# A change to a kernel

A Trainium2 kernel in raw Bass. Each change is traced through the code before it is run; then its result is given, and at the end why.

## The inputs

From the reference program:

~~~python
kernel_name = 'mk_seq_preln_d1_jaxref_r8_e99c20'
~~~

The reference program's inputs, by name, type and shape:

~~~text
L0_attn_hidden_size: float32 [2, 1024, 512]
L0_attn_Wq_c: float32 [192, 512]
L0_attn_bq_c: float32 [192]
L0_attn_Wq_up: float32 [6144, 192]
L0_attn_bq_up: float32 [6144]
L0_attn_Wkv_c: float32 [128, 512]
L0_attn_bkv_c: float32 [128]
L0_attn_Wkv_up: float32 [8192, 64]
L0_attn_bkv_up: float32 [8192]
L0_attn_Wo: float32 [512, 128]
L0_attn_bo: float32 [512]
L0_ffn_k0: bool [512, 512]
L0_ffn_s0: float32 []
L0_ffn_k1: bool [512, 512]
L0_ffn_s1: float32 []
L0_ffn_k2: bool [512, 512]
L0_ffn_s2: float32 []
~~~

## The kernel

This version passes the check below. Parts that the changes do not touch are left out, as marked.

~~~python
from contextlib import ExitStack
import numpy as np
import concourse.bass as bass
# ... lines 4 to 10 stand in the diff
ds = bass.ds
P = 128
NH = 32
NOPE, ROPE, VH = 128, 64, 128
QHEAD = NOPE + ROPE
QL, KVL = 192, 64
QB = QL - P
HID = 512
KT = HID // P
BATCH, SEQ = 2, 1024
TOK = BATCH * SEQ
TT = TOK // P
BLK = 512
NB = TOK // BLK
UN = BLK // P
KEYT = SEQ // P
NG = NB * NH
EPS = 1e-5
SCALE = float(1.0 / np.sqrt(QHEAD))
EXC = round(HID * 0.8)
INH = float(np.float32(-0.8 / (1.0 - 0.8)))
R_WK = QL
R_BK = R_WK + KVL
R_BQ = R_BK + 1
# ... lines 35 to 40 stand in the diff
    with ExitStack() as ctx:
        sb = lambda n, s, d=F32: ctx.enter_context(nc.sbuf_tensor(n, s, d))
        ps = lambda n: ctx.enter_context(nc.psum_tensor(n, [P, 512], F32))
        sem = lambda n: ctx.enter_context(nc.semaphore(n))
        raw = [sb(f"raw{i}", [P, HG, R_N]) for i in range(2)]
        full = sb("w_full", [P, HG, 2, P])
        split = [sb(f"w_split{i}", [P, HG, 3, P], F32R) for i in range(2)]
        wcA, wcB, bqk, bqr = (sb(n, [P, NH]) for n in ("wcA", "wcB", "bqk", "bqr"))
        wcAH, wcAL, wcBHL = (sb(n, [P, NH], F32R) for n in ("wcAH", "wcAL", "wcBHL"))
        scales = sb("scales", [P, HG, 2, ROPE])
        x_all = sb("x_all", [P, TT, HID])
        xn, xnH, xnL = keep["x0"], keep["w0"], sb("xnL", [P, KT, BLK], F32R)
# ... lines 53 to 59 stand in the diff
        kvf, qaf, qbf = sb("kvf", [P, BLK]), sb("qaf", [P, BLK]), sb("qbf", [P, BLK])
        psA, psB, psC = ps("psA"), ps("psB"), ps("psC")
        psT = [ps("psT0"), ps("psT1")]
        psN = ps("psN")
        psE, psF = ps("psE"), ps("psF")
        raw_in = [sem(f"raw_in{i}") for i in range(2)]
        split_out = [sem(f"split_out{i}") for i in range(2)]
        x_half = sem("x_half")
        bias_in, w_in, x_in, absorbed, emptied, rope_done, half_done, split_done, const = (
            sem(n) for n in ("bias_in", "w_in", "x_in", "absorbed", "emptied", "rope_done", "half_done", "split_done", "const"))
        stats, std_done, rstd_done, xn_ready, xn_used, xnH_ready, xnL_ready, wlH_ready, wlL_ready = (
            sem(n) for n in ("stats_p", "std_done", "rstd_done", "xn_ready", "xn_used", "xnH_ready", "xnL_ready",
# ... lines 72 to 79 stand in the diff
        vB = psF[:, 0:HG * W].rearrange("p (h c) -> p h c", c=W)
        ident = keep["ident"]
        block = ctx.enter_context(nc.Block())
        def turns(eng, head, turn):
            head(0)
            with eng.Fori(0, NB - 1) as n:
                turn(n, n + 1)
            turn(NB - 1, None)
        @block.gpsimd
        def _(pool):
            for free in (emptied, proj_out, latent_low, n_out, split_done, xn_used, xnL_ready, xnL_ready, *split_out):
                pool.sem_inc(free, 1)
            nc.gpsimd.memset(ident[:], 0.0).then_inc(const, 1)
            nc.gpsimd.memset(ones[:], 1.0).then_inc(const, 1)
# ... lines 94 to 96 left out
            nc.gpsimd.affine_select(out=ident[:], in_=ident[:], compare_op=ALU.not_equal, fill=1.0, base=0,
                                    pattern=[[-1, P]], channel_multiplier=1).then_inc(const, 1)
            pool.wait_ge(wlH_ready, 1)
            nc.gpsimd.tensor_tensor(wlL[:], wl[:], f32(wlH[:]), ALU.subtract).then_inc(wlL_ready, 1)
            def scale_rope(n, i):
                pool.wait_ge(raw_in[i], 16 * n + 16)
                pool.wait_ge(split_done, 2 * n + i + 1)
                nc.gpsimd.tensor_tensor(full[:, :, :, KVL:P], raw[i][:, :, R_QR:R_N].rearrange("p h (s c) -> p h s c", s=2),
                                        scales[:], ALU.mult).then_inc(rope_done, 1)
            def low_latents(n, which):
                tok = ds(n * BLK, BLK)
                for j in which:
                    src, rows, part = ((kvf, P, "kvT"), (qaf, P, "qa"), (qbf, P, "qb"))[j]
                    pool.wait_ge(proj_out, 3 * n + j + 2)
                    nc.gpsimd.tensor_tensor(keep[part + "L"][0:rows, tok], src[0:rows, :], f32(keep[part + "H"][0:rows, tok]),
                                            ALU.subtract).then_inc(latent_low, 1)
# ... lines 113 to 121 left out
        def _(sp):
            def load(g, i):
                sp.dma_start(raw[i][:], dram["raw"][g].rearrange("p (h c) -> p h c", h=HG)).then_inc(raw_in[i], 16)
            def load_x(n):
                sp.wait_ge(x_in, 16 * n)
                sp.dma_start(x_all[:, UN * n:UN * (n + 1), :],
                             dram["x"][n * BLK:(n + 1) * BLK, :].rearrange("(t p) d -> p t d", p=P)).then_inc(x_in, 16)
# ... lines 129 to 131 left out
            for half, loaded in enumerate((x_half, x_in)):
                sp.dma_start(x_all[:, 2 * half:2 * half + 2, :],
                             dram["x"][2 * half * P:2 * (half + 1) * P, :].rearrange("(t p) d -> p t d", p=P)).then_inc(loaded, 16)
            sp.dma_start(wl[:], dram["wlT"].rearrange("(k p) c -> p k c", p=P)).then_inc(w_in, 16)
            sp.dma_start(pb[:], dram["pb"]).then_inc(w_in, 16)
# ... lines 137 to 157 left out
        def _(pe):
            mm = nc.tensor.matmul
            def turned(n, tiles):
                for t in tiles:
                    pe.wait_ge(xnL_ready, UN * n + t + 1)
                    pe.wait_ge(xn_ready, UN * n + t + 1)
                    for k in range(KT):
                        last = nc.tensor.transpose(psT[t % 2][:, k * P:(k + 1) * P], xn[:, t, k * P:(k + 1) * P], ident[:])
                    last.then_inc(xn_used, 1)
            def project(n, which):
# ... lines 168 to 170 left out
                for j in which:
                    out, c = (psA, psB, psC)[j], slice(j * P, (j + 1) * P)
                    for k in range(KT):
                        mm(out[:], wlH[:, k, c], xnH[:, k, :], start=(k == 0), stop=False)
                        mm(out[:], wlH[:, k, c], xnL[:, k, :], start=False, stop=False)
                        last = mm(out[:], wlL[:, k, c], xnH[:, k, :], start=False, stop=(k == KT - 1))
                    last.then_inc(proj_done, 1)
            def absorb(n, i):
                pe.wait_ge(raw_in[i], 16 * n + 16)
                pe.wait_ge(emptied, 2 * n + i + 1)
                for h in range(HG):
                    right = raw[i][:, h, R_WK:R_WK + W]
                    mm(vA[:, h, :], raw[i][:, h, 0:P], right, start=True, stop=True)
                    last = mm(vB[:, h, :], raw[i][:, h, P:R_BK], right, start=True, stop=True)
                last.then_inc(absorbed, 1)
# ... lines 186 to 196 stand in the diff
                    project(n, (0,))
                    absorb(n, 0)
                    project(n, (1,))
                    absorb(n, 1)
                    project(n, (2,))
# ... lines 202 to 205 left out
                pe.wait_ge(n_out, n + 1)
# ... lines 207 to 213 left out
            pe.wait_ge(wc_ready, 1)
            mm(psA[0:NH, 0:1], bqk[:], ones[:], start=True, stop=True).then_inc(bsum_done, 1)
            banks = (psT[0], psT[1], psE, psF)
            for n in range(NB):
                tok, out = slice(n * BLK, (n + 1) * BLK), banks[n][0:NH, :]
                pe.wait_ge(latent_low, 3 * n + 4)
                mm(out, wcAH[:], keep["qaH"][:, tok], start=True, stop=False)
                mm(out, wcAH[:], keep["qaL"][:, tok], start=False, stop=False)
                mm(out, wcAL[:], keep["qaH"][:, tok], start=False, stop=False)
                mm(out, wcBHL[:], keep["qbH"][:, tok], start=False, stop=False)
                mm(out, wcBHL[:], keep["qbL"][:, tok], start=False, stop=True).then_inc(cT_done, 1)
            for n in range(NB):
                pe.wait_ge(cT_out, n + 1)
                for t in range(UN * n, UN * (n + 1)):
                    last = nc.tensor.transpose(psA[:, t * NH:(t + 1) * NH], cT[:, t * P:(t + 1) * P], ident[0:NH, 0:NH])
            last.then_inc(c_done, 1)
        @block.scalar
        def _(act):
            def deviation(n):
                act.wait_ge(stats, 2 * UN * n + 2 * UN)
                nc.scalar.activation(std[:], mv[:, :, 1], ACT.Sqrt, bias=eps[:]).then_inc(std_done, 1)
            def read_turned(n, tiles):
                for t in tiles:
                    act.wait_ge(xn_used, UN * n + t + 2)
                    nc.scalar.activation(xnH[:, :, t * P:(t + 1) * P], psT[t % 2][:].rearrange("p (k c) -> p k c", k=KT),
                                         ACT.Copy).then_inc(xnH_ready, 1)
            def read_absorbed(n, i):
# ... lines 241 to 243 left out
                heads = ds(g * HG, HG)
                nc.scalar.activation(full[:, :, 0, 0:KVL], vA[:, :, 0:KVL], ACT.Copy, scale=SCALE)
                nc.scalar.activation(full[0:QB, :, 1, 0:KVL], vB[0:QB, :, 0:KVL], ACT.Copy, scale=SCALE)
                nc.scalar.activation(wcA[:, heads], vA[:, :, KVL], ACT.Copy, scale=SCALE)
                nc.scalar.activation(wcB[0:QB, heads], vB[0:QB, :, KVL], ACT.Copy, scale=SCALE)
                nc.scalar.activation(keep["beff"][0:KVL, heads], vB[QB:P, :, KVL + 1], ACT.Copy,
                                     scale=SCALE).then_inc(emptied, 1)
            def head(n):
                act.wait_ge(const, 4)
# ... lines 253 to 258 stand in the diff
                for j in which:
                    out, src, hi = ((kvf, psA, "kvTH"), (qaf, psB, "qaH"), (qbf, psC, "qbH"))[j]
                    act.wait_ge(proj_done, 3 * n + j + 1)
                    nc.scalar.activation(out[:], src[:], ACT.Identity, bias=pb[:, j:j + 1])
                    nc.scalar.activation(keep[hi][:, tok], src[:], ACT.Identity, bias=pb[:, j:j + 1]).then_inc(proj_out, 1)
            def turn(n, nxt):
                if nxt is not None:
                    deviation(nxt)
                act.wait_ge(n_out, n + 1)
# ... lines 268 to 281 left out
            act.wait_ge(bsum_done, 1)
            nc.scalar.activation(bsum[0:NH, :], psA[0:NH, 0:1], ACT.Copy).then_inc(bsum_out, 1)
            act.wait_ge(bsum_out, 1)
            for n, out in enumerate((psT[0], psT[1], psE, psF)):
                act.wait_ge(cT_done, n + 1)
                nc.scalar.activation(cT[:, n * BLK:(n + 1) * BLK], out[0:NH, :], ACT.Identity,
                                     bias=bsum[0:NH, :]).then_inc(cT_out, 1)
        @block.vector
        def _(dve):
            v = nc.vector
            def norm(n):
# ... lines 293 to 304 left out
                v.reciprocal(rstd[:], std[:]).then_inc(rstd_done, 1)
                dve.wait_ge(rstd_done, n + 1)
                dve.wait_ge(xn_used, UN * n + 1)
                for t in range(UN):
                    v.tensor_scalar(xn[:, t, :], rows(t), mv[:, t, 0:1], rstd[:, t:t + 1],
                                    ALU.subtract, ALU.mult).then_inc(xn_ready, 1)
            def low_turned(n, tiles):
                for t in tiles:
                    dve.wait_ge(xnH_ready, UN * n + t + 1)
                    at = (slice(None), slice(None), slice(t * P, (t + 1) * P))
                    v.tensor_tensor(xnL[at], psT[t % 2][:].rearrange("p (k c) -> p k c", k=KT), f32(xnH[at]),
                                    ALU.subtract).then_inc(xnL_ready, 1)
            def split_absorbed(n, i):
                g = 2 * n + i
                heads = ds(g * HG, HG)
                dve.wait_ge(raw_in[i], 16 * n + 16)
                v.scalar_tensor_tensor(out=bqk[:, heads], in0=raw[i][:, :, R_BK], scalar=SCALE,
                                       in1=raw[i][:, :, R_BQ], op0=ALU.mult, op1=ALU.mult)
# ... lines 323 to 325 left out
                high, low = split[i][:, :, 0, :], split[i][:, :, 1, :]
                v.tensor_copy(high, full[:, :, 0, :]).then_inc(half_done, 1)
                v.tensor_copy(split[i][0:QB, :, 2, :], full[0:QB, :, 1, :]).then_inc(half_done, 1)
                dve.wait_ge(half_done, 2 * g + 1)
                v.tensor_tensor(low, full[:, :, 0, :], f32(high), ALU.subtract)
# ... lines 331 to 339 stand in the diff
                if nxt is not None:
                    low_turned(nxt, (0, 1))
                split_absorbed(n, 0)
                if nxt is not None:
                    low_turned(nxt, (2, 3))
                split_absorbed(n, 1)
                if nxt is None:
                    dve.wait_ge(emptied, groups + 1)
                    v.tensor_copy(wcAH[:], wcA[:]).then_inc(wc_high, 1)
                    v.tensor_copy(wcBHL[0:QB, :], wcB[0:QB, :]).then_inc(wc_high, 1)
                    dve.wait_ge(wc_high, 2)
                    v.tensor_tensor(wcAL[:], wcA[:], f32(wcAH[:]), ALU.subtract)
                    v.tensor_tensor(wcBHL[QB:P, :], wcB[0:QB, :], f32(wcBHL[0:QB, :]), ALU.subtract).then_inc(wc_ready, 1)
                dve.wait_ge(n_done, n + 1)
                four = psN[:, 0:UN * KVL].rearrange("p (u c) -> p u c", u=UN)
# ... lines 355 to 367 stand in the diff
            return 1
        if g == NG or (g == NG - 1 and k > 6):
            return 9 * g + k - 3
    return 9 * g + k - 2
def bank(g, k, par):
    return event(g, k) % 2 if isinstance(g, int) else (par + k) % 2
def attention(nc, dram, keep):
    with ExitStack() as ctx:
        sb = lambda n, s, d=F32: ctx.enter_context(nc.sbuf_tensor(n, s, d))
        sem = lambda n: ctx.enter_context(nc.semaphore(n))
        weff, weff_in = keep["weff"], keep["weff_in"]
        wv = [sb(f"wv{i}", [P, VH]) for i in range(2)]
        wvH = [sb(f"wvH{i}", [P, VH], F32R) for i in range(2)]
        wvHL = [sb(f"wvHL{i}", [P, VH], F32R) for i in range(2)]
        qeH = [sb(f"qeH{i}", [P, BLK], F32R) for i in range(2)]
# ... lines 383 to 389 stand in the diff
        bv, ones = sb("bv", [NH, VH]), sb("ones_row", [NH, BLK])
        unit = sb("unit_tile", [P, VH])
        S = ctx.enter_context(nc.psum_tensor("S", [P, 2, SEQ], F32))
        X = ctx.enter_context(nc.psum_tensor("X", [P, 2, BLK], F32))
        O = ctx.enter_context(nc.psum_tensor("O", [P, BLK], F32))
        V = ctx.enter_context(nc.psum_tensor("V", [P, BLK], F32))
        wv_in = [sem(f"wv_in{i}") for i in range(2)]
        row_in = [sem(f"row_in{i}") for i in range(2)]
        names = ("bv_in", "ones_set", "scores_ready", "max_ready", "shift_ready", "probs_ready", "x_filled",
# ... lines 399 to 401 left out
        (bv_in, ones_set, scores_ready, max_ready, shift_ready, probs_ready, x_filled, high_out, low_out,
         recip_ready, recip_out, pv_done, onorm_ready, wv_done, vsum_out,
         wv_split, onorm_high, onorm_low, ffn_in, row_ready, bo_added, projected0, summed0,
         stats0, std0_done) = (sem(n) for n in names)
        ident = keep["ident"]
        projection = [S[:, t // 2, (t % 2) * BLK:(t % 2 + 1) * BLK] for t in range(UN)]
        block = ctx.enter_context(nc.Block())
        def steps(eng, body, after=2):
            for b in range(NB):
                for h in (0, 1):
                    body(b * NH + h, b, h, h)
                with eng.Fori(1, NH // 2 - 1) as pair:
                    for par in range(2):
                        body(b * NH + 2 * pair + par, b, 2 * pair + par, par)
                for h in (NH - 2, NH - 1):
# ... lines 417 to 424 left out
        def _(sp):
# ... lines 426 to 428 left out
            two_on = dram["weff_h"][2:NH]
            sp.dma_start(bv[:], dram["bv"]).then_inc(bv_in, 16)
            sp.dma_start(keep["x0"][:], dram["x"][0:BLK, :].rearrange("(t p) d -> p t d", p=P)).then_inc(ffn_in, 16)
# ... lines 432 to 436 left out
            def body(g, b, h, par):
                if exists(g - 1):
                    last = 1 - par
                    sp.wait_ge(recip_ready, g)
                    with nc.allow_non_contiguous_dma(reason="512 numbers, turned from columns into a row"):
                        sp.dma_start(dram["row"][last].rearrange("(u p) -> p u", p=P),
                                     recip[:, last * UN:(last + 1) * UN]).then_inc(recip_out, 16)
                    sp.wait_ge(recip_out, 16 * g)
                    sp.dma_start(recip_row[last][:], dram["row"][last].partition_broadcast(P)).then_inc(row_in[last], 16)
                if exists(g + 2):
                    load(g + 2, two_on[h] if not isinstance(g, int) else dram["weff_h"][(h + 2) % NH], par)
            steps(sp, body, after=1)
        @block.gpsimd
        def _(pool):
            copied = sem("wv_copied")
# ... lines 452 to 457 stand in the diff
                    nc.gpsimd.memset(keep["eps4"][:], EPS)
                    nc.gpsimd.memset(row[:], 1.0).then_inc(row_ready, 1)
                    pool.wait_ge(row_ready, 1)
                    nc.gpsimd.affine_select(out=row[:], in_=row[:], compare_op=ALU.is_ge, fill=INH, base=EXC - 1,
                                            pattern=[[-P, KT]], channel_multiplier=-1).then_inc(row_ready, 1)
                    pool.wait_ge(row_ready, 2)
                    nc.gpsimd.tensor_scalar(row2[:, :, 0], row[:], 2.0, None, ALU.mult)
                    nc.gpsimd.tensor_scalar(row2[:, :, 1], row[:], -1.0, None, ALU.mult)
                if b == 2:
                    pool.wait_ge(ffn_in, 16 * 9)
                    nc.gpsimd.tensor_scalar(keep["w0"][:], keep["flags"][:, 0], 2.0, -1.0, ALU.mult, ALU.add)
                if b == 3:
                    for t in range(UN):
                        last = nc.gpsimd.tensor_tensor(keep["x0"][:, t, :], keep["x0"][:, t, :], keep["bo"][:], ALU.add)
                    last.then_inc(bo_added, 1)
            def body(g, b, h, par):
                if isinstance(h, int) and h == 1 and 0 < b < NB:
# ... lines 475 to 477 left out
                if exists(g):
                    if not isinstance(g, int) or g >= 2:
                        pool.wait_ge(wv_split, g - 1)
                    pool.dma_start(wv[par][:], dram["wv"][h]).then_inc(wv_in[par], 16)
                if exists(g - 1):
                    i = 1 - par
                    if not isinstance(g, int) or g >= 3:
# ... lines 485 to 493 stand in the diff
                    nc.gpsimd.tensor_tensor(onormLH[0:KVL, :], onorm[0:KVL, :], f32(onormH[0:KVL, :]),
                                            ALU.subtract).then_inc(onorm_low, 1)
            steps(pool, body)
        @block.tensor
        def _(pe):
            mm = nc.tensor.matmul
# ... lines 500 to 503 left out
            def project_queries(g, par):
# ... lines 505 to 507 left out
                b = nxt // NH if isinstance(g, int) else block_now[0]
                tok = slice(b * BLK, (b + 1) * BLK)
                w = weff[1 - par]
                mm(out, w[:, 0, :], keep["qaH"][:, tok], start=True, stop=False)
                mm(out, w[:, 0, :], keep["qaL"][:, tok], start=False, stop=False)
                mm(out, w[:, 1, :], keep["qaH"][:, tok], start=False, stop=False)
                mm(out, w[:, 2, :], keep["qbH"][:, tok], start=False, stop=False)
                mm(out, w[:, 2, :], keep["qbL"][:, tok], start=False, stop=True).then_inc(x_filled, 1)
            def transposes(g, par, unit, k, part):
                out = free_bank(g, k, par)
                for j in range(4):
                    last = nc.tensor.transpose(out[:, j * P:(j + 1) * P],
                                               prob[unit][:, (4 * part + j) * P:(4 * part + j + 1) * P], ident[:])
                last.then_inc(x_filled, 1)
            block_now = [0]
            project_queries(-1, 1)
            def body(g, b, h, par):
                block_now[0] = b
                on, one, two = exists(g), exists(g - 1), exists(g - 2)
                def scores(u):
# ... lines 528 to 531 left out
                    q = slice(u * P, (u + 1) * P)
                    for c in range(2):
                        keys = slice((b // 2) * SEQ + c * BLK, (b // 2) * SEQ + (c + 1) * BLK)
                        out = S[:, u % 2, c * BLK:(c + 1) * BLK]
                        mm(out, qeH[par][:, q], keep["kvTH"][:, keys], start=True, stop=False)
                        mm(out, qeH[par][:, q], keep["kvTL"][:, keys], start=False, stop=False)
                        last = mm(out, qeL[par][:, q], keep["kvTH"][:, keys], start=False, stop=True)
# ... lines 539 to 549 stand in the diff
                if one:
                    pe.wait_ge(probs_ready, 4 * g - 1)
# ... lines 552 to 562 stand in the diff
                    pe.wait_ge(probs_ready, 4 * g)
                    transposes(g, par, 3, 2, 0)
                if one:
                    transposes(g, par, 3, 3, 1)
                if isinstance(g, int) and g == NG:
                    pe.wait_ge(vsum_out, 1)
                    pe.wait_ge(ffn_in, 16 * 9)
                    for t in range(UN):
                        mm(projection[t], keep["vsum"][:, t * P:(t + 1) * P], keep["wo"][:],
                           start=True, stop=True).then_inc(projected0, 1)
                if on:
                    scores(2)
                    pe.wait_ge(probs_ready, 4 * g + 1)
                    transposes(g, par, 0, 4, 0)
                if one:
# ... lines 578 to 590 stand in the diff
                    scores(3)
                    pe.wait_ge(probs_ready, 4 * g + 2)
                    transposes(g, par, 1, 7, 0)
                if two:
                    pe.wait_ge(wv_split, g - 1)
                    pe.wait_ge(onorm_high, 2 * g - 2)
                    pe.wait_ge(onorm_low, g - 1)
                    mm(V[:], wvH[par][:], onormH[:], start=False, stop=False)
                    mm(V[:], wvHL[par][:], onormLH[:], start=False, stop=isinstance(h, int) and h == 1).then_inc(wv_done, 1)
                if on:
                    transposes(g, par, 1, 8, 1)
                if isinstance(h, int) and h == 1 and on:
                    if b:
                        pe.wait_ge(vsum_out, b)
                    else:
                        pe.wait_ge(bv_in, 16)
                        pe.wait_ge(ones_set, 1)
                    mm(V[:], bv[:], ones[:], start=True, stop=False)
            steps(pe, body)
        @block.scalar
        def _(act):
            def high(g, k, par, u, part, p):
                act.wait_ge(x_filled, event(g, k))
                nc.scalar.activation(PTH[p][:, 4 * part:4 * part + 4, u * P:(u + 1) * P],
                                     X[:, bank(g, k, par), :].rearrange("p (k c) -> p k c", k=4), ACT.Copy).then_inc(high_out, 1)
            def high_q(g, h, par):
                act.wait_ge(x_filled, event(g, 6))
                nc.scalar.activation(qeH[1 - par][:], X[:, bank(g, 6, par), :], ACT.Identity,
                                     bias=keep["beff"][:, ds(h, 1)]).then_inc(high_out, 1)
            high_q(-1, 0, 1)
            def body(g, b, h, par):
                on, one = exists(g), exists(g - 1)
                def exp(u):
                    col = par * UN + u
                    act.wait_ge(shift_ready, 4 * g + u + 1)
                    nc.scalar.activation(prob[u][:], S[:, u % 2, :], ACT.Exp, bias=shift[:, col:col + 1],
                                         accum_out=rs[:, col:col + 1]).then_inc(probs_ready, 1)
# ... lines 628 to 643 left out
                if exists(g - 2):
                    nc.scalar.activation(onormLH[KVL:P, :], onorm[0:KVL, :], ACT.Copy).then_inc(onorm_high, 1)
                if isinstance(g, int) and g == NG + 1:
                    act.wait_ge(row_ready, 1)
                    act.wait_ge(stats0, 2 * UN)
                    nc.scalar.activation(keep["std0"][:], keep["mv0"][:, :, 1], ACT.Sqrt,
                                         bias=keep["eps4"][:]).then_inc(std0_done, 1)
                if on:
                    exp(2)
                    if exists(g + 1):
                        high_q(g, h + 1 if not isinstance(g, int) else (h + 1) % NH, par)
# ... lines 655 to 659 left out
        def _(dve):
            v = nc.vector
            def low(g, k, par, u, part, p):
                dve.wait_ge(high_out, event(g, k))
                at = (slice(None), slice(4 * part, 4 * part + 4), slice(u * P, (u + 1) * P))
                v.tensor_tensor(PTL[p][at], X[:, bank(g, k, par), :].rearrange("p (k c) -> p k c", k=4), f32(PTH[p][at]),
                                ALU.subtract).then_inc(low_out, 1)
            def low_q(g, h, par):
                dve.wait_ge(high_out, event(g, 6))
                v.scalar_tensor_tensor(out=qeL[1 - par][:], in0=X[:, bank(g, 6, par), :], scalar=keep["beff"][:, ds(h, 1)],
                                       in1=f32(qeH[1 - par][:]), op0=ALU.add, op1=ALU.subtract).then_inc(low_out, 1)
            low_q(-1, 0, 1)
            def body(g, b, h, par):
                on, one, two = exists(g), exists(g - 1), exists(g - 2)
                def maximum(u):
                    col = par * UN + u
                    dve.wait_ge(scores_ready, 4 * g + u + 1)
# ... lines 677 to 685 stand in the diff
                        dve.wait_ge(pv_done, g - 1)
                        dve.wait_ge(row_in[par], 16 * turns(g - 2, par))
                        if not isinstance(g, int) or g >= 3:
                            dve.wait_ge(wv_done, g - 2)
                        v.tensor_tensor(onorm[:], O[:], recip_row[par][:], ALU.mult).then_inc(onorm_ready, 1)
                    if on:
                        maximum(u)
                    if one:
# ... lines 694 to 696 left out
                    if one:
                        low(g, 2 * u + 1, par, 2 + u, 1, 1 - par)
                    if u == 0 and one:
# ... lines 700 to 702 left out
                        v.reciprocal(recip[:, (1 - par) * UN:(2 - par) * UN],
                                     rs[:, (1 - par) * UN:(2 - par) * UN]).then_inc(recip_ready, 1)
                if isinstance(g, int) and g == NG:
                    dve.wait_ge(bo_added, 1)
                    for t in range(UN):
                        dve.wait_ge(projected0, t + 1)
                        v.tensor_tensor(keep["x0"][:, t, :], projection[t], keep["x0"][:, t, :], ALU.add).then_inc(summed0, 1)
                if isinstance(g, int) and g == NG + 1:
# ... lines 711 to 716 left out
                for u in (2, 3):
# ... lines 718 to 720 left out
                    if u == 3 and isinstance(h, int) and h == 1 and b:
                        dve.wait_ge(wv_done, b * NH)
                        v.tensor_copy(keep["vsum"][:, (b - 1) * BLK:b * BLK], V[:]).then_inc(vsum_out, 1)
# ... lines 724 to 732 left out
def feed_forward(nc, dram, keep):
    with ExitStack() as ctx:
        sb = lambda n, s, d=F32: ctx.enter_context(nc.sbuf_tensor(n, s, d))
        ps = lambda n: ctx.enter_context(nc.psum_tensor(n, [P, 512], F32))
        sem = lambda n: ctx.enter_context(nc.semaphore(n))
# ... lines 738 to 747 left out
        L = [ps(f"L{i}") for i in range(4)]
        C = [ps(f"C{i}") for i in range(4)]
        x_in = [sem(f"x1_in{n}") for n in range(NB)]
# ... lines 751 to 753 left out
        (vs_ready, projected, turned, layers_done, const, w_ready, x_bo, summed, stats, std_done,
         rstd_done, normed, high_in, split_in, relu_done, split_h, y_done, stored, x0_moved) = (sem(n) for n in names)
        ident = keep["ident"]
# ... lines 757 to 763 left out
        def _(sp):
            for n in range(1, NB):
                sp.dma_start(x1[:, UN * n:UN * (n + 1), :],
                             dram["x"][n * BLK:(n + 1) * BLK, :].rearrange("(t p) d -> p t d", p=P)).then_inc(x_in[n], 16)
            with sp.Fori(0, NB - 1) as n:
                sp.wait_ge(y_done, UN * n + 2 * UN)
                sp.dma_start(dram["out"][ds(n * BLK, BLK), :].rearrange("(t p) d -> p t d", p=P), y[:]).then_inc(stored, 16)
            for t in range(UN):
                sp.wait_ge(y_done, UN * NB + t + 1)
                sp.dma_start(dram["out"][(UN * (NB - 1) + t) * P:(UN * (NB - 1) + t + 1) * P, :], y[:, t, :]).then_inc(stored, 16)
            sp.wait_ge(stored, 16 * (NB - 1 + UN) + 1)
        @block.gpsimd
        def _(pool):
# ... lines 777 to 780 left out
            for n in range(1, NB):
                if n < 3:
                    for k in range(KT):
                        last = nc.gpsimd.tensor_scalar(w[n][:, k, :], flags[:, n, k, :], row2[:, k, 0:1], row2[:, k, 1:2],
                                                       ALU.mult, ALU.add)
                    last.then_inc(w_ready, 1)
                pool.wait_ge(x_in[n], 16)
                for t in range(UN * n, UN * (n + 1)):
                    last = nc.gpsimd.tensor_tensor(x1[:, t, :], x1[:, t, :], bo[:], ALU.add)
                last.then_inc(x_bo, 1)
        @block.tensor
        def _(pe):
            mm = nc.tensor.matmul
            def project(n):
                pe.wait_ge(vs_ready, n + 1)
                for t in range(UN):
                    mm(C[t][:], vs[:, t * P:(t + 1) * P], wo[:], start=True, stop=True).then_inc(projected, 1)
            def turn(n):
                pe.wait_ge(normed, UN * n + UN)
                for k in range(KT):
                    for t in range(UN):
                        last = nc.tensor.transpose(C[k][:, t * P:(t + 1) * P], xn2[:, t, k * P:(k + 1) * P], ident[:])
                    last.then_inc(turned, 1)
            def hidden(layer, ready, base, free=None):
                for m in range(KT):
# ... lines 806 to 808 left out
                    for k in range(KT):
# ... lines 810 to 812 left out
                        last = mm(L[m][:], w[layer][:, k, cols], aL[layer][:, k, :], start=False, stop=(k == KT - 1))
                    last.then_inc(layers_done, 1)
            head = turn
            def tail(n, nxt):
# ... lines 817 to 824 left out
                for t in range(UN):
                    tok = slice(t * P, (t + 1) * P)
                    for k in range(KT):
                        if t == 0:
                            pe.wait_ge(split_h, 2 * KT * n + KT + k + 1)
                        mm(L[t][:], aH[2][:, k, tok], w[2][:, k, :], start=(k == 0), stop=False)
                        last = mm(L[t][:], aL[2][:, k, tok], w[2][:, k, :], start=False, stop=(k == KT - 1))
                    last.then_inc(layers_done, 1)
            turns(pe, head, tail)
        @block.scalar
        def _(act):
            def copy_sum(n):
                nc.scalar.activation(vs[:], keep["vsum"][:, ds(n * BLK, BLK)], ACT.Copy).then_inc(vs_ready, 1)
            def deviation(n):
                act.wait_ge(stats, 2 * UN * n + 2 * UN)
                nc.scalar.activation(std[:], mv[:, :, 1], ACT.Sqrt, bias=eps[:]).then_inc(std_done, 1)
            def high(n):
                for k in range(KT):
                    act.wait_ge(turned, KT * n + k + 1)
                    nc.scalar.activation(aH[0][:, k, :], C[k][:], ACT.Copy).then_inc(high_in, 1)
            def relu(n, layer):
                for m in range(KT):
                    i = layer * KT + m
                    act.wait_ge(layers_done, 3 * KT * n + i + 1)
                    if i >= 2:
                        act.wait_ge(split_h, 2 * KT * n + i - 1)
                    nc.scalar.activation(hf[m % 2][:], L[m][:], ACT.Relu, scale=sc2[:, layer:layer + 1])
                    nc.scalar.activation(aH[layer + 1][:, m, :], L[m][:], ACT.Relu,
                                         scale=sc2[:, layer:layer + 1]).then_inc(relu_done, 1)
# ... lines 854 to 869 left out
        def _(dve):
            v = nc.vector
            v.tensor_scalar(sc2[:], sc[:], 2.0, None, ALU.mult).then_inc(const, 1)
            def norm(n):
                dve.wait_ge(x_bo, n)
                for t in range(UN):
                    row_t = x1[:, ds(UN * n + t, 1), :].rearrange("p o d -> p (o d)")
                    dve.wait_ge(projected, UN * n + t + 1)
                    v.tensor_tensor(row_t, C[t][:], row_t, ALU.add).then_inc(summed, 1)
                dve.wait_ge(summed, UN * n + UN)
                v.memset(spare[:], 0.0)
                for t in range(UN):
                    v.bn_stats(st[:, t, :], x1[:, ds(UN * n + t, 1), :].rearrange("p o d -> p (o d)")).then_inc(stats, 1)
# ... lines 883 to 887 left out
                v.reciprocal(rstd[:], std[:]).then_inc(rstd_done, 1)
                dve.wait_ge(rstd_done, n + 1)
                for t in range(UN):
                    v.tensor_scalar(xn2[:, t, :], x1[:, ds(UN * n + t, 1), :].rearrange("p o d -> p (o d)"),
                                    mv[:, t, 0:1], rstd[:, t:t + 1], ALU.subtract, ALU.mult).then_inc(normed, 1)
            def low(n):
                for k in range(KT):
                    dve.wait_ge(high_in, KT * n + k + 1)
                    v.tensor_tensor(aL[0][:, k, :], C[k][:], f32(aH[0][:, k, :]), ALU.subtract).then_inc(split_in, 1)
            def split(n, layer):
                for m in range(KT):
                    dve.wait_ge(relu_done, 2 * KT * n + layer * KT + m + 1)
                    v.tensor_tensor(aL[layer + 1][:, m, :], hf[m % 2][:], f32(aH[layer + 1][:, m, :]),
                                    ALU.subtract).then_inc(split_h, 1)
            def head(n):
                for t in range(UN):
                    v.tensor_scalar(xn2[:, t, :], x0[:, t, :], keep["mv0"][:, t, 0:1], keep["rstd0"][:, t:t + 1],
                                    ALU.subtract, ALU.mult).then_inc(normed, 1)
                low(n)
                dve.wait_ge(x0_moved, 1)
            def tail(n, nxt):
# ... lines 909 to 915 left out
                for t in range(UN):
                    dve.wait_ge(layers_done, 3 * KT * n + 2 * KT + t + 1)
                    v.scalar_tensor_tensor(out=y[:, t, :], in0=L[t][:], scalar=sc[:, 2:3],
                                           in1=x1[:, ds(UN * n + t, 1), :].rearrange("p o d -> p (o d)"),
                                           op0=ALU.mult, op1=ALU.add).then_inc(y_done, 1)
            turns(dve, head, tail)
def layer(nc, dram):
    with ExitStack() as ctx:
        sb = lambda c, n, s, d=F32: c.enter_context(nc.sbuf_tensor(n, s, d))
        keep = {"ident": sb(ctx, "ident", [P, P]), "vsum": sb(ctx, "vsum", [P, TOK])}
        keep |= {
            "x0": sb(ctx, "x0", [P, UN, HID]), "wo": sb(ctx, "wo", [P, HID]), "bo": sb(ctx, "bo", [P, HID]),
            "flags": sb(ctx, "flags", [P, 3, KT, HID], U8), "sc": sb(ctx, "sc", [P, 3]),
            "w0": sb(ctx, "ffn_w0", [P, KT, HID], F32R), "row": sb(ctx, "row", [P, KT]),
            "row2": sb(ctx, "row2", [P, KT, 2]), "eps4": sb(ctx, "eps4", [P, 1]),
            "st0": sb(ctx, "st0", [P, UN, 6]), "mv0": sb(ctx, "mv0", [P, UN, 2]),
            "std0": sb(ctx, "std0", [P, UN]), "rstd0": sb(ctx, "rstd0", [P, UN]),
        }
        with ExitStack() as inner:
            keep |= {
# ... lines 936 to 941 stand in the diff
                "qbH": sb(inner, "qbH", [P, TOK], F32R), "qbL": sb(inner, "qbL", [P, TOK], F32R),
            }
            prepare(nc, dram, keep)
            attention(nc, dram, keep)
        feed_forward(nc, dram, keep)
def laid_out(a):
    t = lambda n: np.asarray(a["L0_attn_" + n])
    wq = t("Wq_up").reshape(NH, QHEAD, QL)
    bq = t("bq_up").reshape(NH, QHEAD)
    wkv = t("Wkv_up").reshape(NH, NOPE + VH, KVL)
    bkv = t("bkv_up").reshape(NH, NOPE + VH)
    twice = np.r_[0:P, P:QL, P:QL]
    raw = np.concatenate([wq[:, :NOPE], wkv[:, :NOPE], bkv[:, :NOPE, None], bq[:, :NOPE, None],
                          wq[:, NOPE:].transpose(0, 2, 1)[:, 0:P],
                          wq[:, NOPE:].transpose(0, 2, 1)[:, np.r_[P:QL, P:QL]]], axis=2)
    wvT = wkv[:, NOPE:].transpose(0, 2, 1)
    bqc = t("bq_c")
    out = {
        "x": t("hidden_size").reshape(TOK, HID),
# ... lines 961 to 967 stand in the diff
    for j in range(3):
        out[f"k{j}"] = np.asarray(a[f"L0_ffn_k{j}"])
        out[f"s{j}"] = np.asarray(a[f"L0_ffn_s{j}"]).reshape(1)
    return {n: np.ascontiguousarray(v) for n, v in out.items()}
def kernel(**inputs):
# ... lines 973 to 979 left out
    dram["weff"] = nc.dram_tensor("weff_scratch", (NH // HG, HG, P, 3 * P), F32, kind="Internal").ap()
    dram["weff_h"] = dram["weff"].rearrange("g h p c -> (g h) p c")
    dram["row"] = nc.dram_tensor("row_scratch", (2, BLK), F32, kind="Internal").ap()
# ... lines 983 to 985 left out
~~~

## The check

Each version is built for the chip and then run in the instruction-level simulator with its race detector on. The run must end, and the outputs must be finite and agree with the reference within bounds. A version can fail by a data race, a semaphore race, a deadlock, NaN or inf, wrong values, a read of memory that it has not written, or a refusal by the build. The simulator fills memory that was never written with NaN and refuses most reads of bytes that still belong to an earlier tile.

## Change 1, to the kernel above

~~~diff
--- before.py
+++ after.py
@@ -4,7 +4,9 @@
 from concourse import mybir
 F32 = mybir.dt.float32
 F32R = mybir.dt.float32r
+F16 = mybir.dt.float16
 U8 = mybir.dt.uint8
+I32 = mybir.dt.int32
 ACT = mybir.ActivationFunctionType
 ALU = mybir.AluOpType
 AX = mybir.AxisListType
@@ -35,6 +37,9 @@
 R_QR = R_BQ + 1
 R_N = R_QR + 2 * ROPE
 HG = 4
+LIFT = float(13 * np.log(2.0))
+NORM_MAX = 23.0
+TINY = 1e-30
 def f32(ap):
     return ap.bitcast(F32)
 def prepare(nc, dram, keep):
@@ -53,7 +58,9 @@
         cT = xn[0:NH].rearrange("p t d -> p (t d)")
         wl = sb("w_latent", [P, KT, 3 * P])
         wlH, wlL = sb("w_latentH", [P, KT, 3 * P], F32R), sb("w_latentL", [P, KT, 3 * P], F32R)
-        pb = sb("proj_bias", [P, 3])
+        pb = sb("proj_bias", [P, 4])
+        wabs, bound, pbabs = sb("w_abs", [P, KT, P]), sb("kv_bound", [P, 1]), sb("kv_bias_abs", [P, 1])
+        power, scale, diag = sb("kv_power", [P, 1]), sb("kv_scale", [P, 1]), sb("kv_diag", [KVL, KVL])
         st, mv = sb("st", [P, UN, 6]), sb("mv", [P, UN, 2])
         std, rstd = sb("std", [P, UN]), sb("rstd", [P, UN])
         eps, ones, spare, bsum = (sb(n, [P, 1]) for n in ("eps", "ones", "spare_p", "bqk_sum"))
@@ -72,8 +79,10 @@
                              "wlH_ready", "wlL_ready"))
         proj_done, proj_out, latent_low, n_done, n_high, n_out = (
             sem(n) for n in ("proj_done", "proj_out", "latent_low", "n_done", "n_high", "n_out"))
-        wc_high, wc_ready, bsum_done, bsum_out, cT_done, cT_out, c_done = (
-            sem(n) for n in ("wc_high", "wc_ready", "bsum_done", "bsum_out", "cT_done", "cT_out", "c_done"))
+        wabs_ready, bound_done, bound_out, power_out, scale_out, diag_ready = (
+            sem(n) for n in ("wabs_ready", "bound_done", "bound_out", "power_out", "scale_out", "diag_ready"))
+        wc_high, wc_ready, bsum_done, bsum_out, cT_done, cT_out, c_done, c_copied = (
+            sem(n) for n in ("wc_high", "wc_ready", "bsum_done", "bsum_out", "cT_done", "cT_out", "c_done", "c_copied"))
         groups = NH // HG
         W = 66
         vA = psE[:, 0:HG * W].rearrange("p (h c) -> p h c", c=W)
@@ -186,11 +195,15 @@
             def head(n):
                 pe.wait_ge(const, 5)
                 turned(n, range(UN))
+                pe.wait_ge(wabs_ready, 2)
+                for k in range(KT):
+                    last = mm(psN[:, UN * KVL:UN * KVL + 1], wabs[:, k, :], ones[:], start=(k == 0), stop=(k == KT - 1))
+                last.then_inc(bound_done, 1)
                 pe.wait_ge(wlL_ready, 1)
             def turn_back(n):
+                pe.wait_ge(diag_ready, 1)
                 for u in range(UN):
-                    last = nc.tensor.transpose(psN[:, u * KVL:(u + 1) * KVL], kvf[0:KVL, u * P:(u + 1) * P],
-                                               ident[0:KVL, 0:KVL])
+                    last = mm(psN[:, u * KVL:(u + 1) * KVL], kvf[0:KVL, u * P:(u + 1) * P], diag[:], start=True, stop=True)
                 last.then_inc(n_done, 1)
             def turn(n, nxt):
                 if nxt is None:
@@ -253,6 +266,10 @@
                 deviation(n)
                 act.wait_ge(w_in, 32)
                 nc.scalar.activation(wlH[:], wl[:], ACT.Copy).then_inc(wlH_ready, 1)
+                for half in range(2):
+                    nc.scalar.activation(wabs[:, :, half * KVL:(half + 1) * KVL], wl[:, :, 0:KVL],
+                                         ACT.Abs).then_inc(wabs_ready, 1)
+                nc.scalar.activation(pbabs[:], pb[:, 3:4], ACT.Abs).then_inc(wabs_ready, 1)
                 read_turned(n, range(UN))
             def read_projected(n, which):
                 tok = ds(n * BLK, BLK)
@@ -331,9 +348,27 @@
                 dve.wait_ge(half_done, 2 * g + 2)
                 v.tensor_tensor(split[i][QB:P, :, 2, :], full[0:QB, :, 1, :], f32(split[i][0:QB, :, 2, :]),
                                 ALU.subtract).then_inc(split_done, 1)
+            def scales_of_values():
+                dve.wait_ge(bound_done, 1)
+                dve.wait_ge(wabs_ready, 3)
+                v.scalar_tensor_tensor(out=bound[:], in0=psN[:, UN * KVL:UN * KVL + 1], scalar=NORM_MAX, in1=pbabs[:],
+                                       op0=ALU.mult, op1=ALU.add).then_inc(bound_out, 1)
+                dve.wait_ge(bound_out, 1)
+                v.tensor_scalar(bound[:], bound[:], TINY, None, ALU.max).then_inc(bound_out, 1)
+                dve.wait_ge(bound_out, 2)
+                v.tensor_scalar(power[:].bitcast(I32), bound[:].bitcast(I32), 0x7F800000, None,
+                                ALU.bitwise_and).then_inc(power_out, 1)
+                dve.wait_ge(power_out, 1)
+                v.reciprocal(scale[:], power[:]).then_inc(scale_out, 1)
+                v.tensor_scalar(keep["inv"][:], power[:], 2.0 ** -14, None, ALU.mult)
+                dve.wait_ge(scale_out, 1)
+                v.tensor_scalar(scale[:], scale[:], 2.0 ** 14, None, ALU.mult).then_inc(scale_out, 1)
+                dve.wait_ge(scale_out, 2)
+                v.tensor_scalar(diag[:], ident[0:KVL, 0:KVL], scale[0:KVL, 0:1], None, ALU.mult).then_inc(diag_ready, 1)
             def head(n):
                 norm(n)
                 low_turned(n, range(UN))
+                scales_of_values()
             def turn(n, nxt):
                 if nxt is not None:
                     norm(nxt)
@@ -355,13 +390,16 @@
                 kvn = keep["kvn"][:, ds(UN * n, UN), :]
                 v.tensor_copy(kvn[:, :, 0:KVL], four).then_inc(n_high, 1)
                 dve.wait_ge(n_high, n + 1)
-                v.tensor_tensor(kvn[:, :, KVL:P], four, f32(kvn[:, :, 0:KVL]), ALU.subtract).then_inc(n_out, 1)
+                v.tensor_tensor(kvn[:, :, KVL:P], four, f32(kvn[:, :, 0:KVL]), ALU.subtract)
+                v.tensor_copy(keep["kv16"][:, ds(UN * n, UN), :], four).then_inc(n_out, 1)
             turns(dve, head, turn)
             dve.wait_ge(bias_in, 16)
             v.tensor_scalar(keep["beff"][KVL:P, :], bqr[KVL:P, :], SCALE, None, ALU.mult)
             dve.wait_ge(c_done, 1)
             v.tensor_copy(keep["c_all"][:].rearrange("p (n h u) -> p n u h", n=NB, h=NH),
-                          psA[:].rearrange("p (n u h) -> p n u h", n=NB, h=NH))
+                          psA[:].rearrange("p (n u h) -> p n u h", n=NB, h=NH)).then_inc(c_copied, 1)
+            dve.wait_ge(c_copied, 1)
+            v.tensor_scalar(keep["c_lift"][:], keep["c_all"][:], LIFT, None, ALU.add)
 def event(g, k):
     if isinstance(g, int):
         if g == -1:
@@ -383,7 +421,8 @@
         qeL = [sb(f"qeL{i}", [P, BLK], F32R) for i in range(2)]
         prob = [sb(f"prob{i}", [P, SEQ]) for i in range(UN)]
         PTH = [sb(f"PTH{i}", [P, KEYT, BLK], F32R) for i in range(2)]
-        PTL = [sb(f"PTL{i}", [P, KEYT, BLK], F32R) for i in range(2)]
+        PTL = [sb(f"PTL{i}", [P, KEYT, BLK], F16) for i in range(2)]
+        wvs = sb("wv_scaled", [P, VH])
         onorm, onormH, onormLH = sb("onorm", [P, BLK]), sb("onormH", [P, BLK], F32R), sb("onormLH", [P, BLK], F32R)
         recip_row = [sb(f"recip_row{i}", [P, BLK]) for i in range(2)]
         mx, shift, rs, recip = (sb(n, [P, 2 * UN]) for n in ("mx", "shift", "rs", "recip"))
@@ -452,6 +491,8 @@
             nc.gpsimd.memset(ones[:], 1.0).then_inc(ones_set, 1)
             nc.gpsimd.memset(unit[:], 1.0).then_inc(ones_set, 1)
             pool.wait_ge(ones_set, 2)
+            nc.gpsimd.tensor_scalar(unit[:], unit[:], keep["inv"][:], None, ALU.mult).then_inc(ones_set, 1)
+            pool.wait_ge(ones_set, 3)
             def ahead(b):
                 row, row2 = keep["row"], keep["row2"]
                 if b == 1:
@@ -485,9 +526,10 @@
                         pool.wait_ge(wv_done, g - 2)
                     pool.wait_ge(wv_in[i], 16 * turns(g - 1, i))
                     nc.gpsimd.tensor_tensor(wvH[i][:], wv[i][:], unit[:], ALU.mult).then_inc(copied, 1)
+                    nc.gpsimd.tensor_tensor(wvs[:], wv[i][:], unit[:], ALU.mult).then_inc(copied, 1)
                     nc.gpsimd.tensor_tensor(wvHL[i][0:KVL, :], wv[i][0:KVL, :], unit[0:KVL, :], ALU.mult)
-                    pool.wait_ge(copied, g)
-                    nc.gpsimd.tensor_tensor(wvHL[i][KVL:P, :], wv[i][KVL:P, :], f32(wvH[i][KVL:P, :]),
+                    pool.wait_ge(copied, 2 * g)
+                    nc.gpsimd.tensor_tensor(wvHL[i][KVL:P, :], wvs[KVL:P, :], f32(wvH[i][KVL:P, :]),
                                             ALU.subtract).then_inc(wv_split, 1)
                 if exists(g - 2):
                     pool.wait_ge(onorm_high, 2 * g - 3)
@@ -539,11 +581,14 @@
                     last.then_inc(scores_ready, 1)
                 def pv(back, first, end):
                     batch = ((g - back) // NH if isinstance(g, int) else b) // 2
-                    for n in range(first, end):
-                        kt, src = n // 2, (PTH, PTL)[n % 2]
-                        ins = mm(O[:], keep["kvn"][:, batch * KEYT + kt, :], src[par if back == 2 else 1 - par][:, kt, :],
-                                 start=(n == 0), stop=(n == 2 * KEYT - 1))
-                    if end == 2 * KEYT:
+                    i = par if back == 2 else 1 - par
+                    for kt in range(first, end):
+                        mm(O[:], keep["kvn"][:, batch * KEYT + kt, :], PTH[i][:, kt, :], start=(kt == 0), stop=False)
+                    if end == KEYT:
+                        for kt in range(KEYT):
+                            half = slice(kt % 2 * KVL, (kt % 2 + 1) * KVL)
+                            ins = mm(O[half, :], keep["kv16"][:, batch * KEYT + kt, :], PTL[i][:, kt, :],
+                                     start=False, stop=(kt >= KEYT - 2))
                         ins.then_inc(pv_done, 1)
                 if on:
                     scores(0)
@@ -552,11 +597,11 @@
                     transposes(g, par, 2, 0, 0)
                 if two:
                     pe.wait_ge(low_out, event(g - 1, 3))
-                    pv(2, 8, 10)
+                    pv(2, 4, 5)
                 if one:
                     transposes(g, par, 2, 1, 1)
                 if two:
-                    pv(2, 10, 16)
+                    pv(2, 5, 8)
                 if on:
                     scores(1)
                 if one:
@@ -578,13 +623,13 @@
                     if not isinstance(g, int) or g >= 2:
                         pe.wait_ge(onorm_ready, g - 1)
                     pe.wait_ge(low_out, event(g, 2))
-                    pv(1, 0, 2)
+                    pv(1, 0, 1)
                 if on:
                     transposes(g, par, 0, 5, 1)
                 if one:
+                    pv(1, 1, 2)
+                if one:
                     pv(1, 2, 4)
-                if one:
-                    pv(1, 4, 8)
                 if exists(g + 1) and on:
                     project_queries(g, par)
                 if on:
@@ -677,9 +722,10 @@
                     v.reduce_max(mx[:, col:col + 1], S[:, u % 2, :], AX.X).then_inc(max_ready, 1)
                 def negated(u):
                     col = par * UN + u
-                    bias = keep["c_all"][:, ds((b * NH + h) * UN + u, 1)]
+                    at = ds((b * NH + h) * UN + u, 1)
+                    bias, lifted = keep["c_all"][:, at], keep["c_lift"][:, at]
                     dve.wait_ge(max_ready, 4 * g + u + 1)
-                    v.scalar_tensor_tensor(out=shift[:, col:col + 1], in0=mx[:, col:col + 1], scalar=bias, in1=bias,
+                    v.scalar_tensor_tensor(out=shift[:, col:col + 1], in0=mx[:, col:col + 1], scalar=bias, in1=lifted,
                                            op0=ALU.add, op1=ALU.subtract, reverse1=True).then_inc(shift_ready, 1)
                 for u in range(2):
                     if u == 1 and two:
@@ -936,6 +982,8 @@
                 "weff": [sb(inner, f"weff{i}", [P, 3, P], F32R) for i in range(2)],
                 "weff_in": [inner.enter_context(nc.semaphore(f"weff_in{i}")) for i in range(2)],
                 "beff": sb(inner, "beff", [P, NH]), "c_all": sb(inner, "c_all", [P, NG * UN]),
+                "c_lift": sb(inner, "c_lift", [P, NG * UN]), "inv": sb(inner, "kv_inv", [P, 1]),
+                "kv16": sb(inner, "kv16", [P, TT, KVL], F16),
                 "kvTH": sb(inner, "kvTH", [P, TOK], F32R), "kvTL": sb(inner, "kvTL", [P, TOK], F32R),
                 "kvn": sb(inner, "kvn", [P, TT, P], F32R),
                 "qaH": sb(inner, "qaH", [P, TOK], F32R), "qaL": sb(inner, "qaL", [P, TOK], F32R),
@@ -961,7 +1009,7 @@
         "raw": raw.reshape(NH // HG, HG, P, R_N).transpose(0, 2, 1, 3).reshape(NH // HG, P, HG * R_N),
         "bqrT": bq[:, NOPE:].T,
         "wlT": np.concatenate([t("Wkv_c").T, t("Wq_c").T[:, twice]], axis=1),
-        "pb": np.stack([t("bkv_c"), bqc[:P], bqc[np.r_[P:QL, P:QL]]], axis=1),
+        "pb": np.stack([t("bkv_c"), bqc[:P], bqc[np.r_[P:QL, P:QL]], t("bkv_c")[np.r_[0:KVL, 0:KVL]]], axis=1),
         "wv": np.concatenate([wvT, wvT], axis=1), "bv": bkv[:, NOPE:],
         "woT": t("Wo").T, "bo": t("bo"),
     }
~~~

### Trace

1. Hunks in order.
   - Constants: `F16`, `I32`, `LIFT` (13 ln 2), `NORM_MAX` 23, `TINY`.
   - `prepare` buffers: `pb` grows to 4 columns; `wabs`, `bound`, `pbabs`, `power`, `scale`, `diag` are new.
   - Seven new semaphores in `prepare`.
   - PE `head`: four matmuls into `psN` column 256. `turn_back`: transpose becomes a matmul with `diag`.
   - ACT `head`: three Abs activations.
   - DVE: `scales_of_values`, an extra `kv16` copy, `c_copied` and `c_lift`.
   - `attention` buffers: `PTL` becomes F16, `wvs` is added.
   - Pool: `unit` is multiplied by `inv`; `wvs` is written; `copied` counts two per head.
   - PE `pv`: high terms per `kt`, all low terms at the end on halves of `O`.
   - DVE `negated`: `in1` is now `c_lift`.
   - `layer`: `c_lift`, `inv`, `kv16`. `laid_out`: fourth `pb` column.

2. Space. Persistent `keep` entries take about 35,500 bytes per partition. The old inner ones take 3,072 + 128 + 2,048 + 16,384 + 8,192 + 32,768 = 62,592. The new ones add 2,048 + 2,048 + 4. `prepare` holds raw 12,352, full 4,096, split 12,288, x_all 32,768, xnL 8,192, wl/wlH/wlL 18,432, kvf/qaf/qbf 6,144, scales 2,048, small ones about 1,200, plus wabs 2,048 and diag 256. The total is about 202,000 against about 212,992 usable, so it fits. In `attention`, `PTL` saves 16,384 and `wvs` costs 512.

3. Shapes of `pb` and `wabs`. `wlT` has 3P = 384 columns and `twice` gives 256, so `Wkv_c.T` has 128 and `bkv_c` has 128 entries. Indexing it with `np.r_[0:KVL, 0:KVL]` gives 128, so the stack is [128, 4]. `wabs` repeats latent columns 0..63 in both halves, so the bound for channel c stands on partitions c and c+64, as `inv` needs for the doubled `wv`.

4. Does PE read `wabs` or `ones` early? ACT waits `w_in` 32, covering `wl` and `pb`, and increments `wabs_ready` to 1, 2 (halves) and 3 (`pbabs`). PE waits 2; DVE waits 3. PE waited `const` 5, which covers `ones` and `ident`. All increments come from ACT in order, so no other increment meets either wait.

5. Can the head deadlock? PE `turned` tiles 2 and 3 need `xnL_ready` 3 and 4, against a start of 2. They come from DVE `low_turned`, fed by ACT `read_turned`, which follows the Abs activations; those wait on nothing further. PE then issues the bound matmuls. DVE reaches `dve.wait_ge(bound_done, 1)` after `low_turned`, which needs only PE's `turned`. `diag_ready` rises in DVE's head, before its `turn`, and `turn_back` waits 1. No cycle.

6. `psN` bank. The bound uses column 256, outside the 0..255 that `turn_back` writes, but in the same bank. DVE's read is followed by `bound_out`, then through the chain to `diag_ready`; PE writes `psN` again only after `pe.wait_ge(diag_ready, 1)`. No collision. Each `turn_back` matmul is a complete group, so clearing the bank's bits costs nothing.

7. The chain in `scales_of_values`. `bound` write → 1, wait 1, in-place max → 2, wait 2, mask → `power_out` 1, wait 1, reciprocal → `scale_out` 1, wait 1, multiply → 2, wait 2, `diag`. Every same-engine read after write has its wait. The first instruction has one PSUM input and one SBUF input. The mask uses int32 views on both sides; the Trainium skill's page on DVE scalar operands says bit-vector mode passes raw bits and takes an immediate as a raw 32-bit pattern. 0x7F800000 keeps the exponent, so `power` is a power of two with `bound`/`power` in [1, 2). How the builder encodes a Python integer there is not shown; a small doubt remains.

8. Range. A row of 512 normalised values has magnitude at most √511 ≈ 22.6, under 23. Scaled values stay below 2^15, inside fp16. `inv` = `power`·2^-14 is the inverse of `scale`. The reciprocal of zero is excluded by `TINY`.

9. `turn_back` as matmul. lhsT `kvf[0:64, 128 tokens]`, rhs `diag` [64, 64], output [128, 64] in the same columns as before. Both are fp32. Only `kvn` and `kv16` come from these columns of `psN`; `kvTH` and `kvTL` stay unscaled, as the scores need.

10. `n_out` moved to the `kv16` copy. Does the unsignalled `kvn` subtract escape it? It precedes the copy on VectorE, a strict FIFO by the PSUM page, with the pipeline drained before the next op; so `n_out` covers both reads of `psN`. `n_high` still gives one per n. `c_lift` reads `c_all` after `c_copied` 1.

11. `unit`. Memsets give `ones_set` 1 and 2; Pool waits 2, multiplies by `keep["inv"]` (written in the earlier block), waits 3. PE's wait of 1 still means `ones` is set. `copied`: body g = 1 gives 2, waits 2; g = 64 gives 128, waits 128; g = 128 gives 256, waits 256.

12. `wvs` has one buffer. Is it overwritten while the previous subtract reads it? In body g the existing head's branch waits `pool.wait_ge(wv_split, g - 1)`, which is the previous body's subtract. At g = 128 that branch is absent, so only Pool order holds. The write and the earlier read of partitions 64..127 use the same partitions on the same Q7 cores, and each core finishes its share first; the skill's warning is about a different core's partitions. This is write after read on one core, likely safe on a chip; the detector's view of it stays a doubt.

13. `pv` high terms. Body g runs `pv(1, 0, 1)`, `pv(1, 1, 2)`, `pv(1, 2, 4)`: kt 0..3, part 0, after `low_out` reached event(g, 2), later than the high write. Next body `pv(2, 4, 5)` and `pv(2, 5, 8)` cover kt 4..7 after event(g-1, 3), the last event of that head. All eight low parts are read after that wait too. The first matmul starts, all 128 partitions × 512 columns get their bits, and the rest add.

14. `PTL` part 0 is now read one body later. Who overwrites it? DVE writes `PTL[par]` for head g at k = 4, after `high_out` event(g, 4), which needs `x_filled` event(g, 4). PE issues transposes k = 4 after `pv(2, 5, 8)` and matmuls complete in order. k = 0..3 write the other buffer. Closed.

15. Halves of `O`. `kv16[:, tile, :]` is [128, 64], so output partitions 0:64 or 64:128, legal column tiles 0 and 64. Row tiles are all full height, and different column tiles may share a bank. Both operands are F16. Even kt add to half 0 and odd kt to half 64; `wv` is the same in both halves, so their sum is right. `pv_done` rises on kt 7, the last issued.

16. `LIFT`. Shift becomes c + LIFT − fl(mx + c), so probabilities reach about 8192 and residuals fit fp16 well; `rs` carries the same factor and `recip` removes it. Rounding of `c_lift` is common to all keys of a query and cancels.

17. Nothing found fails. The riskiest new access is the late read of `PTL` by the low terms, closed by the k = 4 transposes behind `pv(2, 5, 8)`. The remaining doubts are the mask immediate and the detector's view of `wvs` at g = 128. The forecast is a pass.

Verdict before the run: it passes the check (chance of passing: 84 in 100).

### Result

The version passed the check.

## Why change 1 passed

A near version failed with a data race:

~~~text
RaceCondition: Serialization hazard (Pool instruction with Q7 core 4 reading SBUF partitions 64-79 then Pool instruction with Q7 core 0 reading SBUF partitions 64-79): the earlier instruction is Pool instruction #37 and engine Pool is only synchronized with Pool instructions through #34 when the current instruction issues; two Q7 cores both reading, or both writing, the same 16 SBUF partitions at the same time can corrupt data and hang the Pool engine (seen on trn2 hardware). Make the Pool engine wait for the earlier instruction's completion before it issues the current one.
Earlier instruction:
[cut]
~~~

From that version to this one:

~~~diff
--- before.py
+++ after.py
@@ -527,5 +527,5 @@
                     pool.wait_ge(wv_in[i], 16 * turns(g - 1, i))
                     nc.gpsimd.tensor_tensor(wvH[i][:], wv[i][:], unit[:], ALU.mult).then_inc(copied, 1)
-                    nc.gpsimd.tensor_tensor(wvs[KVL:P, :], wv[i][KVL:P, :], unit[KVL:P, :], ALU.mult).then_inc(copied, 1)
+                    nc.gpsimd.tensor_tensor(wvs[:], wv[i][:], unit[:], ALU.mult).then_inc(copied, 1)
                     nc.gpsimd.tensor_tensor(wvHL[i][0:KVL, :], wv[i][0:KVL, :], unit[0:KVL, :], ALU.mult)
                     pool.wait_ge(copied, 2 * g)
~~~

The tightest spot is the Pool work on each head's `wv`. The deciding rule comes from the message: two Q7 cores must not both read, or both write, the same 16 partitions without a wait. Cores are counted from the operand's start partition.

`nc.gpsimd.tensor_tensor(wvH[i][:], wv[i][:], unit[:], ALU.mult)` puts core 4 on partitions 64-79. In the near version the next line started at `KVL`, which put core 0 on 64-79 of the same `wv[i]` and `unit`, with no wait between. The message is cut before it names the pair, but these two are likely Pool #37 and its successor. The full-width `wvs[:]` starts at 0, so core 4 keeps 64-79.

The remaining operation that starts at 64, the `wvHL[i][KVL:P, :]` subtract, issues after `pool.wait_ge(copied, 2 * g)`, which covers both full-width multiplies.

The next body's full-width multiplies come after `pool.wait_ge(wv_split, g - 1)`. At g = 128, where that wait is absent, `pool.wait_ge(wv_done, g - 2)` needs `wv_done` 126. PE gives that only after `onorm_low` 126, from a Pool subtract on cores 0-3, queued behind the last subtract at start 64 on those same cores.

On a chip. No chip run of this version is shown, and a pass in the simulator leaves that open.

The trace in hindsight. The forecast was right, but no step tested the core map that the near version broke; step 11 only counted `copied`.

Step 12 is false twice. "the same partitions on the same Q7 cores": the earlier subtract starts at 64 and uses cores 0-3 on 64-127, while the full-width `wvs` write uses cores 4-7 there. "only Pool order holds": `wv_done` 126 also holds, through `onorm_low` 126.

Step 10 is false in "with the pipeline drained before the next op": the Trainium skill's VectorE page says a next op that is not held starts earlier.

The pass settles step 17's doubt about `wvs` for the simulator; of step 7's mask immediate it shows only that it builds and that the outputs still agree, since `scale` and `inv` cancel.

To carry over. When a Pool instruction is added beside others on the same tile, count its Q7 cores from each operand's start partition, and look for a wait wherever a slice starting at 64 follows or precedes a full-width access.
